# A change to a kernel

A Trainium2 kernel in raw Bass. Each change is traced through the code before it is run; then its result is given, and at the end why.

## The inputs

From the reference program:

~~~python
kernel_name = 'mk_prb_d1_jaxref_r4_f7dfc9'
_drawn_inputs = setup_inputs
def setup_inputs(seed: int=0):
    np.random.seed(seed)
    _w = jnp.asarray
    def _L0_attn_setup():
        import jax, jax.numpy as jnp
        import numpy as np
        B, S, D, H = (2, 512, 512, 16)
        HD = D // H
        def _alibi_slopes(num_heads):
            ratio = 2.0 ** (-8.0 / num_heads)
            return ratio ** jnp.arange(1, num_heads + 1, dtype=jnp.float32)
        key = jax.random.key(seed)
        ks = jax.random.split(key, 9)
        sd = 1.0 / np.sqrt(D)
        inp = {'x': jax.random.normal(ks[0], (B, S, D), dtype=jnp.float32)}
        for i, name in enumerate(['Wq', 'Wk', 'Wv', 'Wo']):
            inp[name] = jax.random.normal(ks[1 + i], (D, D), dtype=jnp.float32) * sd
        for i, name in enumerate(['bq', 'bk', 'bv', 'bo']):
            inp[name] = jax.random.normal(ks[5 + i], (D,), dtype=jnp.float32) * 0.02
        return inp
    _L0_attn_in = _L0_attn_setup()
    def _L0_ffn_setup():
        import jax, jax.numpy as jnp
        import numpy as np
        E = 8
        TOP_K = 2
        D = 512
        F_E = 2048 // E
        EPS = 1e-06
        SCALE = E / TOP_K
        key = jax.random.key(seed)
        ks = jax.random.split(key, 6)
        B, S = (2, 512)
        std = 0.02
        return {'hidden_states': jax.random.normal(ks[0], (B, S, D), jnp.float32), 'router_w': jax.random.normal(ks[1], (E, D), jnp.float32) * std, 'norm_w': jnp.ones((D,), jnp.float32), 'gate_w': jax.random.normal(ks[2], (E, D, F_E), jnp.float32) * std, 'up_w': jax.random.normal(ks[3], (E, D, F_E), jnp.float32) * std, 'down_w': jax.random.normal(ks[4], (E, F_E, D), jnp.float32) * std}
    _L0_ffn_in = _L0_ffn_setup()
    _d = {'L0_attn_x': _L0_attn_in['x'], 'L0_attn_Wq': _L0_attn_in['Wq'], 'L0_attn_bq': _L0_attn_in['bq'], 'L0_attn_Wk': _L0_attn_in['Wk'], 'L0_attn_bk': _L0_attn_in['bk'], 'L0_attn_Wv': _L0_attn_in['Wv'], 'L0_attn_bv': _L0_attn_in['bv'], 'L0_attn_Wo': _L0_attn_in['Wo'], 'L0_attn_bo': _L0_attn_in['bo'], 'L0_ffn_router_w': _L0_ffn_in['router_w'], 'L0_ffn_norm_w': _L0_ffn_in['norm_w'], 'L0_ffn_gate_w': _L0_ffn_in['gate_w'], 'L0_ffn_up_w': _L0_ffn_in['up_w'], 'L0_ffn_down_w': _L0_ffn_in['down_w']}
    _x0 = _d['L0_attn_x']
    _d['L0_attn_x'] = jax.random.normal(jax.random.fold_in(jax.random.key(seed), 1), (2, 2048, 512), dtype=_x0.dtype)
    del _x0
    return _d
def setup_inputs(seed=0):
    import zlib
    import numpy as np
    out = dict(_drawn_inputs(seed))
    spreads = {'L0_ffn_norm_w': (1.0, 0.2)}
    factors = {'L0_attn_bq': 8.0, 'L0_attn_bk': 8.0, 'L0_attn_bv': 3.213, 'L0_attn_bo': 3.144}
    for name, (base, spread) in spreads.items():
        noise = np.random.default_rng([zlib.crc32(name.encode()), seed]).standard_normal(out[name].shape)
        drawn = base * np.exp(spread * noise) if base else spread * noise
        out[name] = jnp.asarray(drawn.astype(out[name].dtype))
    for name, factor in factors.items():
        out[name] = (out[name] * factor).astype(out[name].dtype)
    return out
~~~

## The kernel

This version passes the check below. Parts that the changes do not touch are left out, as marked.

~~~python
from contextlib import ExitStack
import concourse.bass as bass
from concourse import mybir
F32 = mybir.dt.float32
F32R = mybir.dt.float32r
BF16 = mybir.dt.bfloat16
I32 = mybir.dt.int32
U32 = mybir.dt.uint32
ACT = mybir.ActivationFunctionType
ALU = mybir.AluOpType
AX = mybir.AxisListType
P = 128
B, S, D, H = 2, 2048, 512, 16
HD = D // H
E, TOP_K = 8, 2
F = 2048 // E
T = B * S
TT = T // P
# ... lines 19 to 21 left out
CH = 512
# ... lines 23 to 27 left out
NMT = (TOP_K * T + E * (P - 1)) // P
LN_EPS, RMS_EPS = 1e-5, 1e-6
MOE_SCALE = E / TOP_K
SCALE = float(HD) ** -0.5
NEG = -float(2 ** 100)
# ... lines 33 to 81 left out
assert LOOPS * HEADS_RING == NH - 2
def low_count(h, u):
    return NSPLIT * h + sum(SPLIT[:u + 1])
VS = 3 * HD
STEPS_PER_PAIR = 34
class Links:
    def __init__(self, eng, sem):
        self.eng, self.sem, self.base, self.n = eng, sem, 0, 0
    def __call__(self, ins):
        self.n += 1
        ins.then_inc(self.sem, 1)
        self.eng.wait_ge(self.sem, self.base + self.n)
def attention_and_experts(nc, x, Wq, bq, Wk, bk, Wv, bv, Wo, bo, rwT, nw, gate_w, up_w, down_w,
                          cst, rows, alibi, spread, token_pairs, no_pairs, no_rows, out):
    with ExitStack() as top:
        def dram(name, shape, dt):
            return nc.dram_tensor(name, shape, dt).ap()
        q_hi_d, q_lo_d = dram("q_hi_d", [B, D, S], F32), dram("q_lo_d", [B, D, S], F32)
        k_hi_d, k_lo_d = dram("k_hi_d", [B, D, S], F32), dram("k_lo_d", [B, D, S], F32)
        ctx_d = dram("ctx_d", [B * D, S], F32)
        weight_sums_d = dram("weight_sums_d", [NH, S], F32)
        inverse_d = dram("inverse_d", [2, NH, S], F32)
        bias_d = dram("bias_d", [H, 2, S], F32)
        xn_d = dram("xn_d", [T + P, D], F32)
        list_d = dram("list_d", [NMT * P, 2], I32)
        v_d = dram("v_d", [B, H, P, QT * VS], F32)
        def sb(ctx, name, shape, dt):
            return ctx.enter_context(nc.sbuf_tensor(name, shape, dt))
        def ps(ctx, name, shape, dt=F32):
            return ctx.enter_context(nc.psum_tensor(name, shape, dt))
        def sem(ctx, name):
            return ctx.enter_context(nc.semaphore(name))
        consts = sb(top, "consts", [P, 5, P], F32)
        ident, triu, ones = consts[:, 0, :], consts[:, 3, :], consts[:, 4, :]
        mask_r = sb(top, "mask_r", [P, 3, P], BF16)
        ident_r, mask_m, mask_s = mask_r[:, 0, :], mask_r[:, 1, :], mask_r[:, 2, :]
        rows_c = sb(top, "rows_c", [P, E + NMT + 1], F32)
        top_val = sb(top, "top_val", [P, TT, 8], F32)
# ... lines 120 to 125 stand in the diff
            lists = sb(late, "lists", [P, NMT, 2], I32)
            w_hi = sb(late, "gu_hi", [P, E, KD, 2 * F], F32R)
            w_lo = sb(late, "gu_lo", [P, E, KD, 2 * F], F32R)
            output(nc, sb, ps, sem, locals())
            experts(nc, sb, ps, sem, locals())
def project(nc, sb, ps, sem, t):
    x = t["x"]
    consts, mask_r, ident = t["consts"], t["mask_r"], t["ident"]
    top_val, top_idx = t["top_val"], t["top_idx"]
    NJ = 2 * G + TPC
    BANKS = 4
    QK_RING = 4
    with ExitStack() as ctx:
        w_raw = sb(ctx, "w_raw", [P, KD, D], F32)
        w_hi = sb(ctx, "w_hi", [P, 3, KD, D], F32R)
        w_lo = sb(ctx, "w_lo", [P, 3, KD, D], F32R)
        rw_raw = sb(ctx, "rw_raw", [P, KD, E], F32)
        nw_col = sb(ctx, "nw_col", [P, KD], F32)
        rw = sb(ctx, "rw", [P, KD, 2 * E], F32R)
        b_col = sb(ctx, "b_col", [P, 2, G], F32)
        bv_row = sb(ctx, "bv_row", [P, D], F32)
        al_raw = sb(ctx, "al_raw", [H, CH], F32)
        al = sb(ctx, "al", [H, 2, CH], F32R)
        xs = sb(ctx, "xs", [P, 2, TPC, D], F32)
        x_hi = sb(ctx, "x_hi", [P, 2, KD, CH], F32R)
        x_lo = sb(ctx, "x_lo", [P, 2, KD, CH], F32R)
        qk_hi = sb(ctx, "qk_hi", [P, QK_RING, CH], F32R)
        qk_lo = sb(ctx, "qk_lo", [P, QK_RING, CH], F32R)
        v_raw = sb(ctx, "v_raw", [P, TPC, D], F32)
        v_rows = sb(ctx, "v_rows", [P, 2, H, TPC, VS], F32R)
        squares = sb(ctx, "squares", [P, D], F32)
        stats = sb(ctx, "stats", [P, TPC, 6], F32)
        mv = sb(ctx, "mv", [P, TPC, 2], F32)
        ve = sb(ctx, "ve", [P, TPC], F32)
        sd = sb(ctx, "sd", [P, TPC], F32)
        rstd = sb(ctx, "rstd", [P, TPC], F32)
        newton = sb(ctx, "newton", [P, TPC], F32)
        ssq = sb(ctx, "ssq", [P, TPC], F32)
# ... lines 164 to 207 left out
        def x_rows(c):
            return x[bass.ds(c * CH, CH), :].rearrange("(j p) d -> p j d", p=P)
        @block.sync
        def _(sp):
# ... lines 212 to 235 left out
            def chunk(c, par, load):
                sp.wait_ge(xn_ready, TPC * (c + 1))
                sp.dma_start(t["xn_d"][bass.ds(c * CH, CH), :].rearrange("(j p) d -> p j d", p=P),
                             xs[:, par]).then_inc(xn_stored[par], 16)
                for g in range(2 * G):
# ... lines 241 to 243 left out
                    cols = bass.ds((c % (NCH // B)) * CH, CH)
                    for d, s in ((hi_d, qk_hi), (lo_d, qk_lo)):
                        dst = d[bass.ds(c // (NCH // B), 1), rows, cols].rearrange("a r n -> (a r) n")
# ... lines 247 to 253 left out
                dst = t["v_d"][bass.ds(c // (NCH // B), 1), :, :, bass.ds((c % (NCH // B)) * TPC * VS, TPC * VS)]
                sp.dma_start(dst.rearrange("a h p n -> p (a h) n"),
                             v_rows[:, par].rearrange("p h j n -> p h (j n)").bitcast(F32)).then_inc(v_stored[par], 16)
            with nc.sync.Fori(0, NCH // 2 - 1) as i:
# ... lines 258 to 269 left out
        def _(pool):
            for a in range(S // CH):
# ... lines 272 to 276 left out
                nc.gpsimd.tensor_tensor(al[:, 1], al_raw[:, :], al[:, 0].bitcast(F32), ALU.subtract).then_inc(al_ready, 1)
# ... lines 278 to 280 left out
            def v_low(c, par, j):
                pool.wait_ge(v_high_ready, TPC * c + j + 1)
                nc.gpsimd.tensor_tensor(v_rows[:, par, :, j, 2 * HD:VS], v_raw[:, j].rearrange("p (h w) -> p h w", h=H),
                                        v_rows[:, par, :, j, 0:HD].bitcast(F32), ALU.subtract).then_inc(v_low_ready, 1)
            pool.sem_inc(v_low_ready, TPC)
            with nc.gpsimd.Fori(0, NCH // 2) as i:
# ... lines 287 to 290 left out
        def _(act):
# ... lines 292 to 347 left out
            with nc.scalar.Fori(0, NCH // 2 - 1) as i:
# ... lines 349 to 353 left out
        def _(dve):
            step = Links(dve, dve_step)
            def inverse_root(out, var, root):
                step(nc.vector.reciprocal(out, root))
                step(nc.vector.tensor_tensor(newton[:, :], out, out, ALU.mult))
                step(nc.vector.tensor_tensor(newton[:, :], newton[:, :], var, ALU.mult))
                step(nc.vector.tensor_scalar(newton[:, :], newton[:, :], -0.5, 1.5, ALU.mult, ALU.add))
                step(nc.vector.tensor_tensor(out, out, newton[:, :], ALU.mult))
            def norm_stats(c, par):
# ... lines 363 to 370 left out
                nc.vector.tensor_scalar(ve[:, :], mv[:, :, 1], LN_EPS, None, ALU.add).then_inc(ve_ready, 1)
            def normalise(c, par):
                dve.wait_ge(sd_ready, c + 1)
                inverse_root(rstd[:, :], ve[:, :], sd[:, :])
                for j in range(TPC):
                    nc.vector.tensor_scalar(xs[:, par, j], xs[:, par, j], mv[:, j, 0:1], rstd[:, j:j + 1],
                                            ALU.subtract, ALU.mult).then_inc(xn_ready, 1)
            def mean_square(c):
                dve.wait_ge(ssq_ready, 1 + TPC * (c + 1))
                nc.vector.tensor_scalar(ms[:, :], ssq[:, :], 1.0 / D, RMS_EPS, ALU.mult, ALU.add).then_inc(ms_ready, 1)
# ... lines 381 to 383 left out
            def w_low(w):
                dve.wait_ge(w_hi_done, w + 1)
                nc.vector.tensor_tensor(w_lo[:, w], w_raw[:, :, :], w_hi[:, w].bitcast(F32),
                                        ALU.subtract).then_inc(w_split, 1)
            def x_low(c, par, k):
                dve.wait_ge(xh_ready, KD * c + k + 1)
                nc.vector.tensor_tensor(x_lo[:, par, k], xt[:, k % 2], x_hi[:, par, k].bitcast(F32),
                                        ALU.subtract).then_inc(xl_ready, 1)
            def qk_low(c, g):
                dve.wait_ge(qk_hi_ready, 2 * G * c + g + 1)
                nc.vector.scalar_tensor_tensor(qk_lo[:, g % QK_RING], pj[:, g % BANKS], b_col[:, g // G, g % G:g % G + 1],
                                               qk_hi[:, g % QK_RING].bitcast(F32), ALU.add,
                                               ALU.subtract).then_inc(pj_used, 1)
            def keep_values(c, j):
                dve.wait_ge(pj_ready, NJ * c + 2 * G + j + 1)
                dve.wait_ge(v_low_ready, TPC * c + j + 1)
                nc.vector.tensor_tensor(v_raw[:, j], pj[:, j % BANKS], bv_row[:, :], ALU.add).then_inc(pj_used, 1)
            def route(c, par):
# ... lines 402 to 404 left out
                step(nc.vector.tensor_tensor(logits[:, :, :], halves[:, :, 0:E], halves[:, :, E:2 * E], ALU.add))
                step(nc.vector.tensor_tensor(logits[:, :, :], logits[:, :, :],
                                             rms[:, par].unsqueeze(2).to_broadcast([P, TPC, E]), ALU.mult))
# ... lines 408 to 415 left out
                nc.vector.tensor_copy(top_val[:, bass.ds(TPC * c, TPC), :], best[:, :, :])
                step(nc.vector.tensor_copy(top_idx[:, bass.ds(TPC * c, TPC), :], best_at[:, :, :]))
# ... lines 418 to 425 left out
            for k in range(KD):
                last = nc.vector.tensor_scalar(rw_raw[:, k], rw_raw[:, k], nw_col[:, k:k + 1], None, ALU.mult)
            step(last)
            step(nc.vector.tensor_copy(rw[:, :, 0:E], rw_raw[:, :, :]))
            nc.vector.tensor_tensor(rw[:, :, E:2 * E], rw_raw[:, :, :], rw[:, :, 0:E].bitcast(F32),
                                    ALU.subtract).then_inc(rw_ready, 1)
# ... lines 432 to 454 left out
            with nc.vector.Fori(0, NCH // 2 - 1) as i:
# ... lines 456 to 463 left out
        def _(pe):
            def transpose_x(c, par, k):
                pe.wait_ge(xn_ready, TPC * (c + 1))
                pe.wait_ge(xl_ready, KD * c + k + 1)
                for j in range(TPC):
                    last = nc.tensor.transpose(xt[:, k % 2, j * P:(j + 1) * P], xs[:, par, j, k * P:(k + 1) * P], ident)
# ... lines 470 to 503 left out
                        pe.wait_ge(w_split, 2)
                    if ahead and g >= G:
                        transpose_x(c + 1, 1 - par, g - G)
                    qk_tile(c, par, g)
                pe.wait_ge(w_split, 3)
                for j in range(TPC):
                    v_tile(c, par, j)
                router_tiles(c, par)
            with nc.tensor.Fori(0, NCH // 2 - 1) as i:
                chunk(2 * i, 0, True)
                chunk(2 * i + 1, 1, True)
            chunk(NCH - 2, 0, True)
            chunk(NCH - 1, 1, False)
def attend(nc, sb, ps, sem, t):
    ident, ident_r, mask_m, mask_s = t["ident"], t["ident_r"], t["mask_m"], t["mask_s"]
    with ExitStack() as ctx:
        k_st = sb(ctx, "k_st", [P, HEADS_RING, S], F32R)
        q_st = sb(ctx, "q_st", [P, HEADS_RING, S], F32R)
        v_split = sb(ctx, "v_split", [P, HEADS_RING, QT, VS], F32R)
        probs = sb(ctx, "probs", [P, P_RING, CH], F32)
        probs_hi = sb(ctx, "probs_hi", [P, P_RING, CH], F32R)
        probs_lo = sb(ctx, "probs_lo", [P, P_RING, CH], F32R)
        high_sums = sb(ctx, "high_sums", [2 * HD, 2, CH], F32)
        m_part = sb(ctx, "m_part", [P, M_PARTS, QT], F32)
        m_max = sb(ctx, "m_max", [P, QT], F32)
        m_rows = sb(ctx, "m_rows", [QT, 2, P], F32R)
        idx_f = sb(ctx, "idx_f", [P, TT, TOP_K], F32)
        hot = sb(ctx, "hot", [P, TOP_K, TT, E], F32)
        both = sb(ctx, "both", [P, TT, E], F32)
        counts = sb(ctx, "counts", [P, 2, TT, E], F32)
        so_far = sb(ctx, "so_far", [P, TT, E], F32)
        padded_i = sb(ctx, "padded_i", [P, E], I32)
        padded = sb(ctx, "padded", [P, E], F32)
        ends = sb(ctx, "ends", [P, E], F32)
        starts = sb(ctx, "starts", [P, E], F32)
        base = sb(ctx, "base", [P, TT, E], F32)
        slot_f = sb(ctx, "slot_f", [P, TT, TOP_K], F32)
        slot_tile_i = sb(ctx, "slot_tile_i", [P, TT, TOP_K], I32)
# ... lines 542 to 547 stand in the diff
        pairs = sb(ctx, "pairs", [P, TT, TOP_K, 2], I32)
        m_ps = ps(ctx, "m_ps", [P, M_BUFS, M_WIDE])
        s_ps = ps(ctx, "s_ps", [P, S_BUFS, CH])
        o_ps = ps(ctx, "o_ps", [P, 2, CH])
        k_ones = sem(ctx, "k_ones")
        q_ones = sem(ctx, "q_ones")
        q_more_ones = sem(ctx, "q_more_ones")
        st_loaded = [sem(ctx, f"st_loaded{p}") for p in range(HEADS_RING)]
        s_ready = sem(ctx, "s_ready")
        p_ready = sem(ctx, "p_ready")
        pv_done = sem(ctx, "pv_done")
        m_scored = sem(ctx, "m_scored")
        m_taken = sem(ctx, "m_taken")
        m_rows_ready = sem(ctx, "m_rows_ready")
        m_placed = sem(ctx, "m_placed")
        lo_ready = sem(ctx, "lo_ready")
        o_copied = sem(ctx, "o_copied")
        o_added = sem(ctx, "o_added")
        ctx_stored = [sem(ctx, f"ctx_stored{p}") for p in range(2)]
        counts_taken = sem(ctx, "counts_taken")
        hot_ready = sem(ctx, "hot_ready")
        counted = sem(ctx, "counted")
        gap_ready = sem(ctx, "gap_ready")
        ratio_ready = sem(ctx, "ratio_ready")
        ids_loaded = sem(ctx, "ids_loaded")
        slots_ready = sem(ctx, "slots_ready")
        listed = sem(ctx, "listed")
        dve_step = sem(ctx, "dve_step2")
        ST_DMAS = 8
        QCS = S // CH
        block = ctx.enter_context(nc.Block())
        def low_operands(u):
            w = s_span(u)[1]
            return (probs_lo[:, u % P_RING, 0:w], probs[:, u % P_RING, 0:w], probs_hi[:, u % P_RING, 0:w].bitcast(F32))
        def transposed(d, n):
            return d[bass.ds(n // H, 1), bass.ds((n % H) * HD, HD), :].rearrange("a r n -> (a r) n")
        @block.sync
        def _(sp):
            sp.dma_start(pairs[:, :, :, :].rearrange("p a k c -> p (a k c)"), t["token_pairs"]).then_inc(ids_loaded, 16)
            def load(n, r, first=False):
                k_hi, k_lo = transposed(t["k_hi_d"], n), transposed(t["k_lo_d"], n)
                q_hi, q_lo = transposed(t["q_hi_d"], n), transposed(t["q_lo_d"], n)
                bias = t["bias_d"][bass.ds(n % H, 1), :, :].rearrange("a r n -> (a r) n")
                for dst, at, src in ((k_st, 0, k_hi), (q_st, 0, q_hi), (k_st, 32, k_hi), (q_st, 32, q_lo),
                                     (k_st, 64, k_lo), (q_st, 64, q_hi)):
                    sp.dma_start(dst[at:at + HD, r, :].bitcast(F32), src).then_inc(st_loaded[r], 16)
                sp.dma_start(v_split[:, r].rearrange("p t w -> p (t w)").bitcast(F32),
                             t["v_d"][bass.ds(n // H, 1), bass.ds(n % H, 1), :, :].rearrange("a h p n -> (a h p) n")
                             ).then_inc(st_loaded[r], 16)
                if first:
# ... lines 598 to 604 left out
            def store_context(n, qc):
                sp.wait_ge(o_added, 2 + QCS * n + qc + 1)
                at = slice(qc * CH, (qc + 1) * CH)
                sp.dma_start(t["ctx_d"][bass.ds(n * HD, HD), at], high_sums[0:HD, qc % 2, :]).then_inc(ctx_stored[qc % 2], 16)
                sp.dma_start(t["weight_sums_d"][bass.ds(n, 1), at], high_sums[HD:HD + 1, qc % 2, :]).then_inc(ctx_stored[qc % 2], 16)
            load(0, 0, first=True)
            load(1, 1, first=True)
# ... lines 612 to 626 left out
            with nc.sync.Fori(0, LOOPS) as i:
# ... lines 628 to 638 left out
        def _(pool):
# ... lines 640 to 645 left out
            def low_part(n, u):
                pool.wait_ge(p_ready, S_BUFS + NS * n + u + 1)
                nc.gpsimd.tensor_tensor(*low_operands(u), ALU.subtract).then_inc(lo_ready, 1)
            def list_tokens(tiles):
                for a in tiles:
                    for k in range(TOP_K):
                        nc.gpsimd.indirect_dma_start(
                            out=t["list_d"], out_offset=bass.IndirectOffsetOnAxis(ap=t["slot"][:, a, k:k + 1], axis=0),
                            in_=pairs[:, a, k, :], in_offset=None).then_inc(listed, 16)
# ... lines 655 to 664 left out
            first = TT // 2 + 3
            list_tokens(range(0, 5))
            step_n(0, tiles=range(5, first), before=False)
            with nc.gpsimd.Fori(0, LOOPS) as i:
                for k in range(1, HEADS_RING + 1):
                    step_n(HEADS_RING * i + k)
            step_n(NH - 1, tiles=range(first, TT))
# ... lines 672 to 676 left out
        def _(act):
# ... lines 678 to 683 left out
            def weights(n, u):
# ... lines 685 to 688 left out
                if SPLIT[u]:
                    nc.scalar.activation(probs_hi[:, u % P_RING, 0:w], scores, ACT.Exp, scale=SCALE)
                nc.scalar.activation(probs[:, u % P_RING, 0:w], scores, ACT.Exp, scale=SCALE).then_inc(p_ready, 1)
# ... lines 692 to 702 left out
            with nc.scalar.Fori(1, NH) as n:
# ... lines 704 to 706 left out
        def _(dve):
# ... lines 708 to 717 left out
            def maxima_rows(n, placed_before):
# ... lines 719 to 723 left out
                V.tensor_tensor(m_rows[:, 1], src, m_rows[:, 0].bitcast(F32), ALU.subtract).then_inc(m_rows_ready, 1)
            def add_sums(n, qc):
                dve.wait_ge(o_copied, QCS * n + qc + 1)
                high = high_sums[0:HD, qc % 2, :]
                V.tensor_tensor(high, o_ps[2 * HD:VS, qc % 2, :], high, ALU.add).then_inc(o_added, 1)
            def place_tokens():
                numbers, firsts = t["rows_c"][:, 0:E], t["rows_c"][0:1, E:]
                top_val = t["top_val"]
                share = pairs[:, :, :, 1].bitcast(F32)
                V.tensor_tensor(gap[:, :], top_val[:, :, 1], top_val[:, :, 0], ALU.subtract).then_inc(gap_ready, 1)
# ... lines 734 to 736 left out
                                           numbers.unsqueeze(1).to_broadcast([P, TT, E]), ALU.is_equal)
                step(last)
                V.tensor_tensor(both[:, :, :], hot[:, 0], hot[:, 1], ALU.add).then_inc(hot_ready, 1)
                dve.wait_ge(ratio_ready, 1)
                dve.wait_ge(ids_loaded, 16)
                step(V.tensor_scalar(denom[:, :], ratio[:, :], 1.0, None, ALU.add))
                step(V.reciprocal(denom[:, :], denom[:, :]))
                step(V.tensor_scalar(share[:, :, 0], denom[:, :], MOE_SCALE, None, ALU.mult))
                step(V.tensor_tensor(share[:, :, 1], share[:, :, 0], ratio[:, :], ALU.mult))
                dve.wait_ge(counted, 1)
                step(V.tensor_copy(counts[:, :, :, :], o_ps[:, 1, :].rearrange("p (a t e) -> p a t e", a=2, t=TT)))
                dve.sem_inc(counts_taken, 1)
                for e in range(E):
                    last = V.tensor_tensor_scan(so_far[:, :, e], t["ones"][:, 0:TT], counts[:, 1, :, e], 0.0,
                                                ALU.mult, ALU.add)
                step(last)
                step(V.tensor_scalar(padded_i[:, :], so_far[:, TT - 1, :], float(P - 1), None, ALU.add))
                shift = P.bit_length() - 1
                step(V.tensor_scalar(padded_i[:, :], padded_i[:, :], shift, shift, ALU.logical_shift_right,
                                     ALU.logical_shift_left))
                step(V.tensor_copy(padded[:, :], padded_i[:, :]))
                step(V.tensor_tensor_scan(ends[:, :], t["ones"][:, 0:E], padded[:, :], 0.0, ALU.mult, ALU.add))
                step(V.tensor_tensor(starts[:, :], ends[:, :], padded[:, :], ALU.subtract))
                step(V.tensor_tensor(base[:, :, :], so_far[:, :, :], counts[:, 1], ALU.subtract))
                step(V.tensor_tensor(base[:, :, :], base[:, :, :], counts[:, 0], ALU.add))
                step(V.tensor_tensor(base[:, :, :], base[:, :, :], starts[:, :].unsqueeze(1).to_broadcast([P, TT, E]), ALU.add))
                for k in range(TOP_K):
                    last = V.tensor_tensor(hot[:, k], hot[:, k], base[:, :, :], ALU.mult)
                step(last)
                for k in range(TOP_K):
                    last = V.tensor_reduce(slot_f[:, :, k], hot[:, k], AX.X, ALU.add)
                step(last)
                step(V.tensor_copy(slot_tile_i[:, :, :], slot_f[:, :, :]))
                step(V.tensor_scalar(slot_tile_i[:, :, :], slot_tile_i[:, :, :], shift, None, ALU.logical_shift_right))
                step(V.tensor_copy(slot_tile[:, :, :], slot_tile_i[:, :, :]))
                step(V.tensor_scalar(slot_f[:, :, :], slot_f[:, :, :], float(NMT), None, ALU.mult))
                step(V.tensor_scalar(slot_tile[:, :, :], slot_tile[:, :, :], float(P * NMT - 1), None, ALU.mult))
                V.tensor_tensor(t["slot"][:, :, :], slot_f[:, :, :], slot_tile[:, :, :], ALU.subtract).then_inc(slots_ready, 1)
                step(V.tensor_tensor(passed[:, :, :], firsts.unsqueeze(2).to_broadcast([1, NMT + 1, E]),
# ... lines 776 to 781 stand in the diff
            for m in range(NM):
                take_maximum(0, m)
            fold_maxima(0)
            maxima_rows(0, False)
            def step_n(n, maxima=True, before=True):
                for kind, u, back in ATTEND:
                    if back and not before:
                        continue
                    if kind == "O":
                        add_sums(n - back, u)
                    if maxima and kind == "M":
                        take_maximum(n + 1, u)
                    if maxima and kind == "X":
                        fold_maxima(n + 1)
                    if maxima and kind == "W":
                        maxima_rows(n + 1, True)
            step_n(0, before=False)
            start = step.n
            per = 1
            with nc.vector.Fori(0, LOOPS) as i:
                for k in range(1, HEADS_RING + 1):
                    n = HEADS_RING * i + k
                    step.base, step.n = start + (n - 1) * per, 0
                    step_n(n)
                    assert step.n == per, step.n
            step_n(NH - 1, maxima=False)
            add_sums(NH - 1, QCS - 1)
        @block.tensor
        def _(pe):
            def maximum_tile(n, r, m, first=False):
                qt, part = M_UNITS[m]
                k0, w = m_span(m)
                if m >= M_BUFS:
                    pe.wait_ge(m_taken, M_SLOTS * n + m - M_BUFS + 1)
                elif not first:
                    pe.wait_ge(m_rows_ready, n)
                for c0 in range(0, w, CH):
                    cw = min(CH, w - c0)
                    diagonal = k0 + c0 + cw == (qt + 1) * P
# ... lines 821 to 826 left out
            def transpose_maxima(n):
                pe.wait_ge(m_taken, M_SLOTS * (n + 1))
                nc.tensor.transpose(m_ps[0:QT, NM % M_BUFS, 0:P], m_max[:, :], ident).then_inc(m_scored, 1)
# ... lines 830 to 840 left out
            def value_products(n, r, u):
# ... lines 842 to 845 left out
                at = slice(q0 - qc * CH, CH)
                place = u % P_RING
                if SPLIT[u]:
                    pe.wait_ge(lo_ready, low_count(n, u))
                    nc.tensor.matmul(o_ps[0:VS, qc % 2, at], v_split[:, r, kt, :], probs_hi[:, place, 0:w],
                                     start=(kt == 0), stop=True, skip_group_check=True)
                    last = nc.tensor.matmul(o_ps[0:VS, qc % 2, at], v_split[:, r, kt, :], probs_lo[:, place, 0:w],
                                            start=False, stop=True, skip_group_check=True)
                else:
                    pe.wait_ge(p_ready, S_BUFS + NS * n + u + 1)
                    last = nc.tensor.matmul(o_ps[0:VS, qc % 2, at], v_split[:, r, kt, :].bitcast(F32), probs[:, place, 0:w],
# ... lines 857 to 865 left out
            for m in range(NM):
                maximum_tile(0, 0, m, first=True)
# ... lines 868 to 888 left out
            with nc.tensor.Fori(0, LOOPS) as i:
# ... lines 890 to 895 left out
def output(nc, sb, ps, sem, t):
# ... lines 897 to 903 left out
    with ExitStack() as ctx:
# ... lines 905 to 946 left out
        def _(sp):
            rows_of = lambda d: d.rearrange("n (a b) -> (n a) b", b=NH * S // P)
            def columns(u):
                return u // (NU // B), bass.ds((u % (NU // B)) * UW, UW)
            def load_sums(u, par):
                b, at = columns(u)
                sp.dma_start(sums[:, par], t["ctx_d"][bass.ds(b * D, D), at].rearrange("(g p) n -> p g n", p=P)).then_inc(sums_loaded[par], 16)
            def load_inverses(u, par):
                b, at = columns(u)
                for part in range(2):
                    sp.dma_start(inv_st[part * H:(part + 1) * H, par, :].bitcast(F32),
                                 t["inverse_d"][part, bass.ds(b * H, H), at]).then_inc(inv_loaded[par], 16)
            def x_rows(d, u):
                return d[bass.ds(u * UW, UW), :].rearrange("(j p) d -> p j d", p=P)
            def load_x(u, r):
                sp.dma_start(xb[:, r], x_rows(t["x"], u)).then_inc(x_loaded[r], 16)
            def load_weights(e, half):
                for part, name in enumerate(("gate_w", "up_w")):
                    src = t[name][bass.ds(e, 1), half * KH * P:(half + 1) * KH * P, :]
# ... lines 966 to 986 left out
            sp.dma_start(t["lists"][:, :, :].rearrange("p n c -> p (n c)"),
# ... lines 988 to 1002 left out
            with nc.sync.Fori(0, NU // X_RING - 1) as i:
# ... lines 1004 to 1011 left out
        def _(pool):
            pool.wait_ge(small_loaded, 32)
            def add_bias(u, r):
                pool.wait_ge(x_loaded[r], 16 * (u // X_RING + 1))
                for j in range(TPU):
                    nc.gpsimd.tensor_tensor(xb[:, r, j], xb[:, r, j], bo_row[:, :], ALU.add).then_inc(xb_ready, 1)
            def place(w, e, r):
                half = r % 2
                return w[:, bass.ds(e, 1), half * KH:(half + 1) * KH, :].rearrange("p a k f -> p (a k) f")
            with nc.gpsimd.Fori(0, NU // X_RING) as i:
                for r in range(X_RING):
# ... lines 1023 to 1025 left out
                    nc.gpsimd.tensor_tensor(place(w_lo, e, r), w_raw[:, r % 2], place(w_hi, e, r).bitcast(F32),
                                            ALU.subtract).then_inc(w_lo_ready, 1)
        @block.scalar
        def _(act):
# ... lines 1030 to 1038 left out
            with nc.scalar.Fori(0, NU // X_RING) as i:
                for r in range(X_RING):
# ... lines 1041 to 1043 left out
                    dst = w_hi[:, bass.ds(e, 1), half * KH:(half + 1) * KH, :].rearrange("p a k f -> p (a k) f")
                    nc.scalar.activation(dst, w_raw[:, half], ACT.Copy).then_inc(w_hi_ready, 1)
        @block.vector
        def _(dve):
# ... lines 1048 to 1054 left out
            V.tensor_tensor(inv_lo, inv, inv_hi.bitcast(F32), ALU.subtract).then_inc(inv_ready, 1)
# ... lines 1056 to 1058 left out
            V.tensor_tensor(wo_lo[:, :, :], wo_raw, wo_hi[:, :, :].bitcast(F32), ALU.subtract).then_inc(wo_ready, 1)
            def context(u, r):
                dve.wait_ge(sums_loaded[r % 2], 16 * (u // 2 + 1))
                dve.wait_ge(inv_spread, u + 1)
                V.tensor_tensor(sums[:, r % 2], sums[:, r % 2], inv_ps[:, r % 2], ALU.mult).then_inc(ctx_ready, 1)
                dve.wait_ge(hi_ready, u + 1)
                V.tensor_tensor(ctx_lo[:, r % 2], sums[:, r % 2], ctx_hi[:, r % 2].bitcast(F32), ALU.subtract).then_inc(lo_ready, 1)
            def take(u, r):
                dve.wait_ge(projected, 2 + u + 1)
                dve.wait_ge(xb_ready, TPU * (u + 1))
                for j in range(TPU):
                    V.tensor_tensor(xb[:, r, j], out_ps[:, r % 2, j], xb[:, r, j], ALU.add).then_inc(taken, 1)
            def unit(u, r, ahead=True):
                if ahead:
                    context(u + 1, r + 1)
                take(u, r)
            context(0, 0)
            with nc.vector.Fori(0, NU // X_RING - 1) as i:
                for r in range(X_RING):
                    unit(X_RING * i + r, r)
            for r in range(X_RING):
                unit(NU - X_RING + r, r, ahead=r < X_RING - 1)
        @block.tensor
        def _(pe):
            def spread_inverses(u, r, first=False):
                pe.wait_ge(inv_loaded[r % 2], 32 * (u // 2 + 1))
                if not first:
                    pe.wait_ge(ctx_ready, u - 1)
                for g in range(G):
                    last = nc.tensor.matmul(inv_ps[:, r % 2, g], spread[:, g * P:(g + 1) * P], inv_st[:, r % 2, :],
                                            start=True, stop=True)
                last.then_inc(inv_spread, 1)
            def project_unit(u, r):
                pe.wait_ge(lo_ready, u + 1)
                pe.wait_ge(taken, TPU * (u + 1))
                for j in range(TPU):
                    rows = slice(j * P, (j + 1) * P)
                    for g in range(G):
                        for n, (lhs, w) in enumerate(((ctx_hi, wo_hi), (ctx_hi, wo_lo), (ctx_lo, wo_hi))):
                            last = nc.tensor.matmul(out_ps[:, r % 2, j], lhs[:, r % 2, g, rows], w[:, g, :],
                                                    start=(g == 0 and n == 0), stop=(g == G - 1 and n == 2))
                last.then_inc(projected, 1)
            pe.wait_ge(spread_ready, 1)
            for u in range(2):
                spread_inverses(u, u, first=True)
            pe.wait_ge(wo_ready, 1)
            with nc.tensor.Fori(0, NU // X_RING - 1) as i:
                for r in range(X_RING):
                    project_unit(X_RING * i + r, r)
                    spread_inverses(X_RING * i + r + 2, r)
            for r in range(X_RING):
                project_unit(NU - X_RING + r, r)
# ... lines 1111 to 1117 stand in the diff
        row_in = sb(ctx, "row_in", [P, 2], I32)
        row_out = sb(ctx, "row_out", [P, 2], I32)
        share = sb(ctx, "share", [P, 2], F32)
        xg = sb(ctx, "xg", [P, 2, D], F32)
        x_hi = sb(ctx, "ex_hi", [P, 2, KD, P], F32R)
        x_lo = sb(ctx, "ex_lo", [P, 2, KD, P], F32R)
        th = sb(ctx, "th", [P, 2, F], F32)
        gated = sb(ctx, "gated", [P, 2, F], F32)
        inner = sb(ctx, "inner", [P, 2, F], F32)
        inner_t = sb(ctx, "inner_t", [P, 2, KF, P], F32)
        y = sb(ctx, "y", [P, 2, D], F32)
        xt_ps = ps(ctx, "xt_ps", [P, 2, KD, P])
        h_ps = ps(ctx, "h_ps", [P, 2, 2 * F])
        it_ps = ps(ctx, "it_ps", [P, 2, CH])
        y_ps = ps(ctx, "y_ps", [P, 2, D])
        w_down_loaded = sem(ctx, "w_down_loaded")
        held = sem(ctx, "held")
        row_in_ready = sem(ctx, "row_in_ready")
        share_ready = sem(ctx, "share_ready")
        xg_loaded = [sem(ctx, f"xg_loaded{p}") for p in range(2)]
        x_turned = sem(ctx, "x_turned")
        x_hi_ready = sem(ctx, "ex_hi_ready")
        x_lo_ready = sem(ctx, "ex_lo_ready")
        h_ready = sem(ctx, "h_ready")
        th_ready = sem(ctx, "th_ready")
        gated_ready = sem(ctx, "gated_ready")
        inner_ready = sem(ctx, "inner_ready")
        inner_turned = sem(ctx, "inner_turned")
# ... lines 1146 to 1164 stand in the diff
        def _(pool):
            def hold():
                pool.sem_inc(held, 1)
            def fetch(n, p):
                pool.wait_ge(x_turned, n + 1)
                hold()
                nc.gpsimd.tensor_copy(row_in[:, p:p + 1], lists[:, bass.ds(n, 1), 0]).then_inc(row_in_ready, 1)
                pool.wait_ge(row_in_ready, n + 1)
                hold()
                nc.gpsimd.indirect_dma_start(out=xg[:, p, :], out_offset=None, in_=t["xn_d"],
                                             in_offset=bass.IndirectOffsetOnAxis(ap=row_in[:, p:p + 1], axis=0)
                                             ).then_inc(xg_loaded[p], 16)
# ... lines 1177 to 1207 stand in the diff
                act.wait_ge(x_turned, 2 + n + 1)
                act.wait_ge(h_ready, n + 1)
                nc.scalar.activation(x_hi[:, p], xt_ps[:, p], ACT.Copy).then_inc(x_hi_ready, 1)
            def half_tanh(n, p):
# ... lines 1212 to 1232 stand in the diff
            def low(n, p):
                dve.wait_ge(x_hi_ready, n + 1)
                V.tensor_tensor(x_lo[:, p], xt_ps[:, p], x_hi[:, p].bitcast(F32), ALU.subtract).then_inc(x_lo_ready, 1)
            def gate(n, p):
                dve.wait_ge(th_ready, n + 1)
                V.scalar_tensor_tensor(gated[:, p], th[:, p], 1.0, h_ps[:, p, 0:F], ALU.add, ALU.mult).then_inc(gated_ready, 1)
                dve.wait_ge(gated_ready, n + 1)
                dve.wait_ge(inner_turned, n + 1)
                V.scalar_tensor_tensor(inner[:, p], gated[:, p], 0.5, h_ps[:, p, F:2 * F], ALU.mult, ALU.mult).then_inc(inner_ready, 1)
            def take_turned(n, p):
                dve.wait_ge(inner_turned, 2 + n + 1)
                dve.wait_ge(y_made, n + 1)
                V.tensor_copy(inner_t[:, p], it_ps[:, p, 0:F].rearrange("p (k n) -> p k n", k=KF)).then_inc(inner_t_ready, 1)
            for s in (x_lo_ready, inner_ready, inner_t_ready):
                dve.sem_inc(s, 2)
            low(0, 0)
            low(1, 1)
            gate(0, 0)
            def step(n, p, left):
                take_turned(n, p)
                if left > 1:
                    gate(n + 1, 1 - p)
                if left > 2:
                    low(n + 2, p)
            over_tiles(nc.vector, step)
        @block.tensor
        def _(pe):
            def expert_of(n):
                return pe.value_load(tile_expert[0:1, bass.ds(n, 1)], min_val=0, max_val=E - 1)
            def turn_rows(n, p):
                pe.wait_ge(xg_loaded[p], 16 * (n // 2 + 1))
                pe.wait_ge(x_lo_ready, n + 1)
                for k in range(KD):
                    last = nc.tensor.transpose(xt_ps[:, p, k], xg[:, p, k * P:(k + 1) * P], ident)
                last.then_inc(x_turned, 1)
            def gate_up(n, p):
                e = expert_of(n)
                pe.wait_ge(x_lo_ready, 2 + n + 1)
                pe.wait_ge(inner_ready, n + 1)
                for k in range(KD):
                    for m, (lhs, w) in enumerate(((x_hi, w_hi), (x_hi, w_lo), (x_lo, w_hi))):
                        rhs = w[:, bass.ds(e, 1), k, :].rearrange("p a f -> p (a f)")
# ... lines 1275 to 1277 left out
            def turn_inner(n, p):
                pe.wait_ge(inner_ready, 2 + n + 1)
                pe.wait_ge(inner_t_ready, n + 1)
                for k in range(KF):
                    last = nc.tensor.transpose(it_ps[:, p, k * P:(k + 1) * P], inner[:, p, k * P:(k + 1) * P], ident)
                last.then_inc(inner_turned, 1)
            def down(n, p):
# ... lines 1285 to 1288 left out
                for k in range(KF):
                    rhs = w_down[:, bass.ds(e, 1), k, :].rearrange("p a n -> p (a n)")
# ... lines 1291 to 1297 left out
            def step(n, p, left):
                if left > 1:
                    gate_up(n + 1, 1 - p)
                turn_inner(n, p)
                if left > 2:
                    turn_rows(n + 2, p)
                down(n, p)
            over_tiles(nc.tensor, step)
def kernel(**inputs):
# ... lines 1307 to 1314 left out
    arrays = {
# ... lines 1316 to 1320 left out
        "cst": np.concatenate([i == j, np.where(j <= i, 0.0, NEG), np.where(j >= i, 0.0, NEG), i < j,
                               np.ones((P, P))], axis=1).astype(f32),
        "rows": np.tile(np.concatenate([np.arange(E), P * np.arange(NMT + 1)]).astype(f32), (P, 1)),
        "alibi": ((2.0 ** (-8.0 / H)) ** np.arange(1, H + 1)[:, None] * np.arange(1 - S, 1)[None, :] / SCALE).astype(f32),
        "spread": np.tile(np.arange(H)[:, None] == np.arange(D)[None, :] // HD, (2, 1)).astype(f32),
        "token_pairs": np.stack([np.repeat(i + P * np.arange(TT)[None, :], TOP_K, axis=1),
                                 np.zeros((P, TT * TOP_K))], axis=-1).reshape(P, -1).astype(np.int32),
        "no_pairs": np.stack([T + np.arange(NMT * P) // NMT, np.zeros(NMT * P)], axis=-1).reshape(P, -1).astype(np.int32),
# ... lines 1329 to 1337 left out
~~~

## The check

Each version is built for the chip and then run in the instruction-level simulator with its race detector on. The run must end, and the outputs must be finite and agree with the reference within bounds. A version can fail by a data race, a semaphore race, a deadlock, NaN or inf, wrong values, a read of memory that it has not written, or a refusal by the build. The simulator fills memory that was never written with NaN and refuses most reads of bytes that still belong to an earlier tile.

## Change 1, to the kernel above

~~~diff
--- before.py
+++ after.py
@@ -120,6 +120,7 @@
         top_idx = sb(top, "top_idx", [P, TT, 8], U32)
         slot = sb(top, "slot", [P, TT, TOP_K], U32)
         tile_expert = sb(top, "tile_expert", [1, NMT + 1], I32)
+        add_after = sb(top, "add_after", [1, NMT + 1], I32)
         project(nc, sb, ps, sem, locals())
         attend(nc, sb, ps, sem, locals())
         with ExitStack() as late:
@@ -542,6 +543,8 @@
         slot_tile = idx_f
         passed = sb(ctx, "passed", [1, NMT + 1, E], F32)
         te_f = sb(ctx, "te_f", [1, NMT + 1], F32)
+        opens = sb(ctx, "opens", [1, NMT + 1], F32)
+        past = sb(ctx, "past", [1, NMT + 1], F32)
         gap = sb(ctx, "gap", [P, TT], F32)
         ratio = sb(ctx, "ratio", [P, TT], F32)
         denom = sb(ctx, "denom", [P, TT], F32)
@@ -776,6 +779,17 @@
                                      ends[0:1, :].unsqueeze(1).to_broadcast([1, NMT + 1, E]), ALU.is_ge))
                 step(V.tensor_reduce(te_f[:, :], passed[:, :, :], AX.X, ALU.add))
                 V.tensor_scalar(t["tile_expert"][:, :], te_f[:, :], float(E - 1), None, ALU.min)
+                after = t["add_after"]
+                V.memset(opens[:, 0:1], 1.0)
+                V.tensor_tensor(opens[:, 1:], te_f[:, 1:], te_f[:, 0:NMT], ALU.not_equal)
+                V.tensor_scalar(past[:, :], te_f[:, :], float(E), None, ALU.is_ge)
+                step(V.tensor_scalar(after[:, :], firsts, float(P), 0.0, ALU.subtract, ALU.max))
+                step(V.tensor_tensor(opens[:, :], opens[:, :], past[:, :], ALU.max))
+                step(V.tensor_scalar(after[:, :], after[:, :], 8, 4, ALU.logical_shift_right, ALU.logical_shift_left))
+                step(V.tensor_copy(past[:, :], after[:, :]))
+                step(V.tensor_scalar(opens[:, :], opens[:, :], 16.0, None, ALU.mult))
+                step(V.tensor_tensor(opens[:, :], opens[:, :], past[:, :], ALU.add))
+                V.tensor_copy(after[:, :], opens[:, :])
             V.memset(q_st[ROW_BIAS:P, 0, :].bitcast(F32), 1.0).then_inc(q_ones, 1)
             place_tokens()
             step(V.memset(m_part[:, :, :], NEG))
@@ -1111,7 +1125,7 @@
                 if r < X_RING - 2:
                     spread_inverses(NU - X_RING + r + 2, r)
 def experts(nc, sb, ps, sem, t):
-    ident, tile_expert, lists = t["ident"], t["tile_expert"], t["lists"]
+    ident, tile_expert, add_after, lists = t["ident"], t["tile_expert"], t["add_after"], t["lists"]
     w_hi, w_lo, out = t["w_hi"], t["w_lo"], t["out"]
     with ExitStack() as ctx:
         w_down = sb(ctx, "w_down", [P, E, KF, D], F32)
@@ -1146,19 +1160,17 @@
         inner_t_ready = sem(ctx, "inner_t_ready")
         y_made = sem(ctx, "y_made")
         y_scaled = sem(ctx, "y_scaled")
-        added = sem(ctx, "added")
+        added = [sem(ctx, f"added{p}") for p in range(2)]
         block = ctx.enter_context(nc.Block())
-        def over_tiles(engine, step):
+        def over_tiles(engine, step, at=0):
             loops = (NMT - 3) // 2
-            with engine.Fori(0, loops) as i:
+            with engine.Fori(at, loops) as i:
                 for p in range(2):
                     step(2 * i + p, p, NMT)
             for tile in range(2 * loops, NMT):
                 step(tile, tile % 2, NMT - tile)
         @block.sync
         def _(sp):
-            for p in range(2):
-                sp.wait_ge(xg_loaded[p], 16)
             for e in range(E):
                 sp.dma_start(w_down[:, e], t["down_w"][e].rearrange("(k p) n -> p k n", p=P)).then_inc(w_down_loaded, 16)
         @block.gpsimd
@@ -1177,31 +1189,39 @@
             def take_shares(n, p):
                 nc.gpsimd.tensor_copy(row_out[:, p:p + 1], lists[:, bass.ds(n, 1), 0])
                 nc.gpsimd.tensor_copy(share[:, p:p + 1], lists[:, bass.ds(n, 1), 1].bitcast(F32)).then_inc(share_ready, 1)
-            def add_rows(n, p):
+            def add_rows(n, p, first):
                 pool.wait_ge(share_ready, n + 1)
+                if not first:
+                    after = pool.value_load(add_after[0:1, bass.ds(n, 1)], min_val=16, max_val=16 * (NMT // 2 + 1))
+                    pool.wait_ge(added[1 - p], after)
+                elif n:
+                    pool.wait_ge(added[1 - p], 16)
                 pool.wait_ge(y_scaled, 2 + n + 1)
                 hold()
                 nc.gpsimd.indirect_dma_start(out=out, out_offset=bass.IndirectOffsetOnAxis(ap=row_out[:, p:p + 1], axis=0),
-                                             in_=y[:, p, :], in_offset=None, compute_op=ALU.add).then_inc(added, 16)
+                                             in_=y[:, p, :], in_offset=None, compute_op=ALU.add).then_inc(added[p], 16)
             pool.sem_inc(x_turned, 2)
             for n in range(2):
                 fetch(n, n)
             take_shares(0, 0)
             for n in range(2, 4):
                 fetch(n, n % 2)
-            def step(n, p, left):
-                add_rows(n, p)
+            def step(n, p, left, first=False):
+                add_rows(n, p, first)
                 if left > 4:
                     fetch(n + 4, p)
                 if left > 1:
                     take_shares(n + 1, 1 - p)
-                pool.wait_ge(added, 16 * (n + 1))
             loops = (NMT - 4) // 2
-            with nc.gpsimd.Fori(0, loops) as i:
+            for n in range(4):
+                step(n, n % 2, NMT, first=n < 3)
+            with nc.gpsimd.Fori(2, loops) as i:
                 for p in range(2):
                     step(2 * i + p, p, NMT)
             for n in range(2 * loops, NMT):
                 step(n, n % 2, NMT - n)
+            for p in range(2):
+                pool.wait_ge(added[p], 16 * len(range(p, NMT, 2)))
         @block.scalar
         def _(act):
             def high(n, p):
@@ -1212,21 +1232,25 @@
                 act.wait_ge(h_ready, 2 + n + 1)
                 act.wait_ge(inner_ready, n + 1)
                 nc.scalar.activation(th[:, p], h_ps[:, p, 0:F], ACT.Tanh, scale=0.5).then_inc(th_ready, 1)
-            def scale(n, p):
+            def scale(n, p, first):
                 act.wait_ge(y_made, 2 + n + 1)
                 act.wait_ge(share_ready, n + 1)
+                if not first:
+                    act.wait_ge(added[p], 16 * (n // 2))
                 nc.scalar.activation(y[:, p], y_ps[:, p], ACT.Copy, scale=share[:, p:p + 1]).then_inc(y_scaled, 1)
             act.sem_inc(y_scaled, 2)
             high(0, 0)
             high(1, 1)
             half_tanh(0, 0)
-            def step(n, p, left):
+            def step(n, p, left, first=False):
                 if left > 1:
                     half_tanh(n + 1, 1 - p)
                 if left > 2:
                     high(n + 2, p)
-                scale(n, p)
-            over_tiles(nc.scalar, step)
+                scale(n, p, first)
+            for n in range(2):
+                step(n, n, NMT, first=True)
+            over_tiles(nc.scalar, step, at=1)
         @block.vector
         def _(dve):
             V = nc.vector
~~~

### Trace

1. Hunks in order.
 - Top level: new `add_after` [1, NMT+1] I32.
 - `attend`: new `opens` and `past`, [1, NMT+1] F32.
 - `place_tokens`: ten added DVE instructions, of which six go through `step` and the last writes `add_after`.
 - `experts`: unpacks `add_after`. `added` becomes two semaphores, `over_tiles` gains `at`, and the sync queue loses two waits on `xg_loaded`.
 - Pool: `add_rows` gains a wait on `added[1 - p]` and increments `added[p]`. The per-step wait on `added` goes, four tiles are peeled, and two waits are put at the end.
 - Scalar: `scale` gains a wait on `added[p]`, and two tiles are peeled.

2. Constants. T = 4096, so NMT = (8192 + 1016) // 128 = 71 and tiles run 0..70. Each new row takes 72 × 4 = 288 bytes per partition, which is small growth. The whole total cannot be formed because several ring sizes are left out.

3. The table arithmetic. `firsts` is `rows_c[0:1, E:]`, which holds 128·n for n = 0..71. Subtracting 128 and clamping at 0 gives 128·max(n-1, 0). A right shift of 8 and a left shift of 4 give 16·((n-1)//2). `opens` adds 16 where the tile's expert differs from the previous tile's, or where `te_f >= 8`.
 - n = 3: 16, or 32 if it opens.
 - n = 36: 16·17 = 272, or 288.
 - n = 70: 16·34 = 544, or 560.
 The load declares min 16 and max 16·(35+1) = 576, so every value from n = 3 upward lies inside. All fp32 values stay under 9088 and are exact integers.

4. Are the added DVE instructions ordered among themselves? `te_f` is closed by its own `step`. The `opens` memset covers column 0 and the `not_equal` covers columns 1..71, so they do not overlap. `past` and `after` follow, and the `step` on `after` stands behind all of them on the in-order Vector queue. Then `max`, shift, copy into `past`, multiply and add each have a `step`. The copy into `past` follows a waited read of `past`. The last `tensor_copy(after...)` is followed by `step(V.memset(m_part...))` after the call returns. Every dependent pair has a wait.

5. Are the operands legal? The float tensor_scalar into I32 and the double shift in place have the same form as the `padded_i` lines. Both tensor inputs of each tensor_tensor start at partition 0, in one quadrant. The six extra steps are absorbed by `start = step.n`, and `per = 1` still counts only the loop body.

6. Who writes `add_after` before Pool reads it? DVE does, in the block of `attend`. Pool reads it in `experts`, two blocks later, after the whole of `output`. `tile_expert` travels the same route to PE, and no engine writes `add_after` in between.

7. Which adds may now overlap? For n = 1 and 2 the waits are `added[1 - p] >= 16`, and the opposite parity then holds exactly one earlier add. For n ≥ 3 that opens an expert, the wait is 16·((n+1)//2), every earlier add of the other parity. For a tile that does not open one, only add n-1 may be in flight: add n-3 was needed by `scale(n-1)`, and add n-2 by `scale(n)`, whose wait is 16·(n//2).

8. Can tiles n-1 and n share an output row when n does not open? Both hold tokens of one expert, and a token picks an expert once. Padding row T+p appears only in the last tile of an expert, or in tiles past the end. The former is followed by an opening tile, and the latter have `past` = 1. An expert with no tokens still changes `te_f` by `not_equal`. The rows are disjoint, so the lost-update hazard the Trainium skill's DMA page describes for accumulating DMAs on the same bytes does not arise.

9. Would two scatters in flight to one tensor be flagged anyway? `list_tokens` already issues scatter after scatter into `list_d` with no wait between those calls, so disjoint rows in one tensor are accepted there.

10. Can partial increments meet a wait? Add n+2 is issued after `y_scaled`, hence after `scale(n+2)`, hence after all 16 increments of add n. Each semaphore has one DMA in flight. This matches the DMA page's rule of one semaphore per in-flight slot.

11. Is `y[:, p]` safe? `scale(n)` overwrites what add n-2 reads. For n = 2 the wait is 16, for n = 36 it is 288, and for n = 70 it is 560, the full count of earlier even adds. The peel covers tiles 0 and 1, `Fori(1, 34)` covers 2..67, and the tail covers 68..70.

12. Is `row_out` safe? In step n, `take_shares(n + 1, 1 - p)` rewrites the column that add n-1 used, and add n-1 may still be moving data, as the removed wait no longer stands there. Who reads the column? The add goes out on Pool; by the DMA page, SWDGE descriptors are computed by Q7 cores, so the offsets are needed while descriptors are generated. `take_shares(n)` stands behind add n-1 on Pool, and `add_rows(n)` waits `share_ready, n + 1`, so all cores finished that copy, and their part of add n-1 before it, ahead of `take_shares(n+1)`. That covers the Q7-cores warning too. If the checker instead holds the index read open until the DMA completes, this is a race. The Trainium skill does not say how a checker attributes it.

13. Is `share` safe? `take_shares(n+1)` rewrites the column read by `scale(n-1)`. Pool has already waited for that tile's `y_scaled` in `add_rows(n-1)`.

14. Do the removed sync waits carry an order? They only delayed the `w_down` loads behind two gathers into `xg`. No buffer of those gathers overlaps `w_down` within this scope, and `xg_loaded` says nothing about stores in `output`. PE still waits on `xg_loaded` in `turn_rows`.

15. Trips and deadlock. Pool: tiles 0..3 peeled, `Fori(2, 33)` covers 4..65, tail 66..70. Tile 66 has left 5 and fetches 70. `scale(n)` needs add n-2, which needs `scale(n-2)` and earlier adds. `fetch(n+4)` needs `turn_rows(n+2)`, which PE runs before `down(n)`. There is no cycle. The final waits are 16·36 = 576 and 16·35 = 560, matching 36 even and 35 odd tiles.

16. Weighing. The counts, bounds, peels and row disjointness hold. The riskiest access is the rewrite of `row_out` beside an add in flight; it closes through `pool.wait_ge(share_ready, n + 1)` if indices are consumed at descriptor generation, and a data race is the alternative. The version is expected to pass, with that reservation.

Verdict before the run: it passes the check (chance of passing: 66 in 100).

### Result

The version failed with a data race.

~~~text
RaceCondition: Single-core race (core 0)
WRITE(row_out) without proper synchronization with prior op READ(row_out) that updates added0 to 32, but this WRITE only waited on added0 >= 16.
Prior Instruction I-8189 :  PL DMACopy out=[dt.float32@out_set:[[512, 4224], [1, 512]]] in=[dt.float32@y_set:[[1024, 128], [1, 512]], dt.int32@row_out_set:[[2, 128], [1, 1]], R[Pool_last_index_8187]] queue=qPoolDynamic mode=Copy oob_is_err=True cce_op=AluOpType.add single_packet=False ant_dge_precooked=False  update:S[added0]+=16
Current Instruction I-8224 :  PL TensorCopy out=[dt.int32@row_out_set:[[2, 128], [1, 1]]] in=[dt.int32@lists_set+8:[[142, 128], [2, 1]]] 
~~~

## Trying a fix

Step 12 names this race as its alternative. I-8189 is add 2, reading `row_out` column 0 and raising `added0` to 32; I-8224 is `take_shares(4)`, which rewrites that column in Pool step 3, after only `added0 >= 16`. The rewrite needs the full count.

~~~diff
--- before.py
+++ after.py
@@ -1212,4 +1212,6 @@
                     fetch(n + 4, p)
                 if left > 1:
+                    if not first:
+                        pool.wait_ge(added[1 - p], 16 * ((n + 1) // 2))
                     take_shares(n + 1, 1 - p)
             loops = (NMT - 4) // 2
~~~

At n = 3 the wait is 32, so add 2 has ended before its column is rewritten; at n = 69 it is 560, all earlier even adds. Steps 0 to 2 need nothing more. Add n is already issued, so it may still run beside add n-1, and `scale(n + 1)` needs the same count, so no cycle appears. The remaining risks are a later fault hidden by this one, such as overlapping accumulates into `out`, and the extra wait expression in the loop. Chance of passing: 87 in 100.

The patched version passed the check.

The run confirms that the rewrite of `row_out` lacked the count of the add that read it; the patched version was not run on a chip. The patch cures the fault and keeps the overlap of adds n-1 and n. It gives up the early copies for tile n+1, and the `share` copy now waits too, though it needs no such wait. The run shows no overlap race on `out`.

## Why change 1 failed

The deciding rule comes from the message: the index tile is an input of the DMACopy, and its read counts as open until the DMA's semaphore update. Before the change, `pool.wait_ge(added, 16 * (n + 1))` closed each step. Harm on a chip is unclear: by the Trainium skill's DMA page Q7 cores compute the descriptors, and a Pool copy queued after the add is waited for, which suggests the indices were already consumed.

The trace in hindsight. Step 12 went wrong. It found the exact pair, then closed it: "ahead of `take_shares(n+1)`. That covers the Q7-cores warning too." It assumed that the index read ends with descriptor generation, and left the other reading as a reservation, which step 16 ranked below a pass.

The printed code pointed the other way. `fetch(n + 4, p)` still rewrites `row_in` only after a completion wait: it waits for `x_turned`, which PE raises after `xg_loaded` of the gather that used the column. Listing what the deleted wait protected gives `out`, `y` and `row_out`. The new waits cover the first two; the third had none of its own until the patched version put one ahead of `take_shares`.

The deciding counts in steps 3, 11 and 15 hold. One slip is harmless: step 3 says that all values stay under 9088, but `firsts` reaches 128·71 = 9088 itself, which fp32 still holds exactly.

To carry over. When a completion wait on an indirect DMA is loosened, check the index tile's next write as well as the data tile's: under this checker the index read stays open until the DMA's semaphore update.
